# A change to a kernel

A Trainium2 kernel in Tile. Each change is traced through the code before it is run; then its result is given, and at the end why.

## The inputs

From the reference program:

~~~python
kernel_name = 'mk_adj_resnorm_d2_adj_256_fabafa'
def setup_inputs(seed: int = 0):
    np.random.seed(seed)
    _w = jnp.asarray
    def _rec_inputs():
        import jax
        import jax.numpy as jnp
        _gk = jax.random.key(seed)
        x = -0.0002928 + 1 * jax.random.normal(jax.random.fold_in(_gk, 1), (16, 1024, 256), jnp.float32)
        _a = jax.random.bernoulli(jax.random.fold_in(_gk, 2), 0.03125, (1024, 1024))
        _a = jnp.logical_or(_a, jnp.swapaxes(_a, -1, -2))
        _a = jnp.logical_or(_a, jnp.eye(1024, dtype=bool))
        _af = _a.astype(jnp.float32)
        _af = _af * jax.random.uniform(jax.random.fold_in(_gk, 3), (1024, 1024), jnp.float32, 0.05, 5.06092)
        adj = _af
        return x, adj
    x, adj = _rec_inputs()
    def _L0_gnn_setup():
        import jax, jax.numpy as jnp
        import numpy as np
        HEADS = 4
        key = jax.random.key(seed)
        k1, k2, k3 = jax.random.split(key, 3)
        B, N, C = (16, 1024, 256)
        x = jax.random.normal(k1, (B, N, C), dtype=jnp.float32)
        para = jnp.ones((1, C, 32, 32), dtype=jnp.float32)
        adj = jax.random.normal(k2, (N, N), dtype=jnp.float32)
        kv_w = jax.random.normal(k3, (C, 2 * C), dtype=jnp.float32) * 0.02
        return {'x': x, 'para': para, 'adj': adj, 'kv_w': kv_w}
    _L0_gnn_all = _L0_gnn_setup()
    _L0_gnn_in = {k: v for k, v in _L0_gnn_all.items() if k in ('para', 'kv_w', )}
    del _L0_gnn_all
    def _L1_gnn_setup():
        import jax, jax.numpy as jnp
        import numpy as np
        EPS = 1e-05
        def _batchnorm(x, gamma, beta):
            mu = jnp.mean(x, axis=0)
            var = jnp.var(x, axis=0)
            return (x - mu) * jax.lax.rsqrt(var + EPS) * gamma + beta
        key = jax.random.key(seed)
        ks = jax.random.split(key, 4)
        b, n, d, h, o = (32, 2048, 256, 512, 256)
        features = jax.random.normal(ks[0], (b, n, d), dtype=jnp.float32)
        A = jax.random.uniform(ks[1], (n, n), dtype=jnp.float32)
        lim1 = float(np.sqrt(6.0 / (d + h)))
        W1 = jax.random.uniform(ks[2], (h, d), minval=-lim1, maxval=lim1, dtype=jnp.float32)
        b1 = jnp.zeros((h,), jnp.float32)
        lim2 = float(np.sqrt(6.0 / (h + o)))
        W2 = jax.random.uniform(ks[3], (o, h), minval=-lim2, maxval=lim2, dtype=jnp.float32)
        b2 = jnp.zeros((o,), jnp.float32)
        g1 = jnp.ones((h,), jnp.float32)
        be1 = jnp.zeros((h,), jnp.float32)
        g2 = jnp.ones((o,), jnp.float32)
        be2 = jnp.zeros((o,), jnp.float32)
        return {'features': features, 'A': A, 'W1': W1, 'b1': b1, 'g1': g1, 'be1': be1, 'W2': W2, 'b2': b2, 'g2': g2, 'be2': be2}
    _L1_gnn_all = _L1_gnn_setup()
    _L1_gnn_in = {k: v for k, v in _L1_gnn_all.items() if k in ('W1', 'b1', 'g1', 'be1', 'W2', 'b2', 'g2', 'be2', )}
    del _L1_gnn_all
    return {
        "x": x,
        "adj": adj,
        "L0_gnn_para": _L0_gnn_in["para"],
        "L0_gnn_kv_w": _L0_gnn_in["kv_w"],
        "L1_gnn_W1": _L1_gnn_in["W1"],
        "L1_gnn_b1": _L1_gnn_in["b1"],
        "L1_gnn_g1": _L1_gnn_in["g1"],
        "L1_gnn_be1": _L1_gnn_in["be1"],
        "L1_gnn_W2": _L1_gnn_in["W2"],
        "L1_gnn_b2": _L1_gnn_in["b2"],
        "L1_gnn_g2": _L1_gnn_in["g2"],
        "L1_gnn_be2": _L1_gnn_in["be2"],
    }
~~~

## The kernel

This version passes the check below. Parts that the changes do not touch are left out, as marked.

~~~python
from contextlib import ExitStack
import numpy as np
import concourse.bass as bass
import concourse.tile as tile
from concourse import mybir
from concourse.masks import make_identity
from concourse._compat import with_exitstack
F32 = mybir.dt.float32
I32 = mybir.dt.int32
AF = mybir.ActivationFunctionType
ALU = mybir.AluOpType
AX = mybir.AxisListType
PSUM = bass.MemoryType.PSUM
DRAM = bass.MemoryType.DRAM
P = 128
HALF = 512
EPS = 1e-5
DEN_LIMIT = 1e25
@with_exitstack
def general_path(
    ctx: ExitStack,
    tc: tile.TileContext,
# ... lines 23 to 35 left out
):
    nc = tc.nc
    B, N, C = x.shape
    H = 4
    D = C // H
    NCH = N // P
    CC = C // P
    FH = W1.shape[0]
    HC = FH // P
    scale = float((1.0 + 1e-06) / (np.sqrt(D) + 1e-06))
    const = ctx.enter_context(tc.tile_pool(name="g_const", bufs=1))
    small = ctx.enter_context(tc.tile_pool(name="g_small", bufs=4))
    dram = ctx.enter_context(tc.tile_pool(name="g_scratch", bufs=1, space=DRAM))
    ps_s = ctx.enter_context(tc.tile_pool(name="g_ps_s", bufs=2, space=PSUM))
    ps_t = ctx.enter_context(tc.tile_pool(name="g_ps_t", bufs=2, space=PSUM))
    ps_o = ctx.enter_context(tc.tile_pool(name="g_ps_o", bufs=2, space=PSUM))
    def tile_s(name):
        return ps_s.tile([P, N], F32, tag="s", name=name)
    def tile_t(name):
        return ps_t.tile([P, HALF], F32, tag="t", name=name)
    def tile_o(name):
        return ps_o.tile([P, D], F32, tag="o", name=name)
    x1_d = [dram.tile([P, NCH, C], F32, tag=f"x1_{b}", name=f"x1_{b}") for b in range(B)]
    h_d = [dram.tile([P, HC, N], F32, tag=f"h_{b}", name=f"h_{b}") for b in range(B)]
    ident = const.tile([P, P], F32, name="ident")
    make_identity(nc, ident)
    mean_w = const.tile([P, P], F32, name="mean_w")
    nc.gpsimd.memset(mean_w, 1.0 / C)
    ones = const.tile([P, 1], F32, name="ones")
    nc.gpsimd.memset(ones, 1.0)
    mhalf = const.tile([P, NCH], F32, name="mhalf")
    nc.gpsimd.memset(mhalf, -0.5)
    def rsqrt(dst, src, eps):
        n = dst.shape[1]
        if eps:
            nc.gpsimd.tensor_scalar(dst, src, eps, None, ALU.add)
            src = dst
        nc.gpsimd.tensor_tensor(dst, src, mhalf[:, :n], ALU.pow)
    def layernorm(t, name):
        st = small.tile([P, NCH, 6], F32, tag="ln_st", name=f"st_{name}")
        mv = small.tile([P, NCH, 2], F32, tag="ln_mv", name=f"mv_{name}")
        rstd = small.tile([P, NCH], F32, tag="ln_rs", name=f"rs_{name}")
        for n in range(NCH):
            nc.vector.bn_stats(st[:, n, :], t[:, n, :])
            nc.vector.bn_aggr(mv[:, n, :], st[:, n, :])
        rsqrt(rstd, mv[:, :, 1], EPS)
        for n in range(NCH):
            nc.vector.tensor_scalar(
                t[:, n, :], t[:, n, :], mv[:, n, 0:1], rstd[:, n : n + 1], ALU.subtract, ALU.mult
            )
    cols = {}
    def load_columns():
        for name, src, k in (
            ("b1", b1, HC), ("g1", g1, HC), ("be1", be1, HC),
            ("b2", b2, CC), ("g2", g2, CC), ("be2", be2, CC),
        ):
            cols[name] = const.tile([P, k], F32, name=f"col_{name}")
            nc.gpsimd.dma_start(cols[name], src.rearrange("(k p) -> p k", p=P))
    w1T = const.tile([P, CC, FH], F32, name="w1T")
    w2T = const.tile([P, HC, C], F32, name="w2T")
    graph = ExitStack()
    adj_pool = graph.enter_context(tc.tile_pool(name="g_adj", bufs=1))
    adj_s = adj_pool.tile([P, NCH, N], F32, name="adj_s")
    with (
        tc.tile_pool(name="g_l0c", bufs=1) as l0c,
        tc.tile_pool(name="g_xp", bufs=3) as xp,
        tc.tile_pool(name="g_xTp", bufs=2) as xTp,
        tc.tile_pool(name="g_crp", bufs=1) as crp,
        tc.tile_pool(name="g_wgp", bufs=NCH) as wgp,
        tc.tile_pool(name="g_qkv", bufs=2) as qkv,
        tc.tile_pool(name="g_pp", bufs=3) as pp,
        tc.tile_pool(name="g_ptp", bufs=3) as ptp,
    ):
        para_s = l0c.tile([P, CC, N], F32, name="para_s")
        kvw_s = l0c.tile([P, CC, 2 * C], F32, name="kvw_s")
        st = {}
        def load_x(b):
            t = xp.tile([P, NCH, C], F32, tag="x", name=f"x_{b}")
            nc.sync.dma_start(t, x[b].rearrange("(n p) c -> p n c", p=P))
            st[b] = {"x": t}
# ... lines 116 to 120 left out
        def prologue(b):
            s = st[b]
            xt = s["x"]
            steps = []
            def step(f, *a):
                steps.append((f, a))
            def begin():
                s["xT"] = xTp.tile([P, CC, N], F32, tag="xT", name=f"xT_{b}")
                csum = small.tile([P, NCH], F32, tag="csum", name=f"csum_{b}")
                nc.vector.tensor_reduce(csum, xt, AX.X, ALU.add)
                s["ncol"] = small.tile([P, NCH], F32, tag="ncol", name=f"ncol_{b}")
                nc.vector.tensor_scalar(s["ncol"], csum, -1.0 / C, None, ALU.mult)
            def transpose_x(c, half):
                pt = tile_t(f"pxT_{b}_{c}_{half}")
                for j in range(4):
                    nc.tensor.transpose(
                        pt[:, j * P : (j + 1) * P], xt[:, 4 * half + j, c * P : (c + 1) * P], ident
                    )
                nc.vector.tensor_copy(s["xT"][:, c, half * HALF : (half + 1) * HALF], pt)
            def row_means():
                ps = tile_s(f"pcr_{b}")
                for half in range(2):
                    hs = slice(half * HALF, (half + 1) * HALF)
                    for c in range(CC):
                        nc.tensor.matmul(
                            ps[:, hs], mean_w, s["xT"][:, c, hs], start=(c == 0), stop=(c == CC - 1)
                        )
                s["crow"] = crp.tile([P, N], F32, tag="crow", name=f"crow_{b}")
                nc.scalar.copy(s["crow"], ps)
            def weights(n):
                w = wgp.tile([P, N], F32, tag="wg", name=f"wg_{b}_{n}")
                nc.scalar.activation(w, s["crow"], AF.Abs, bias=s["ncol"][:, n : n + 1])
                nc.scalar.activation(w, w, AF.Tanh, scale=0.5)
                nc.vector.scalar_tensor_tensor(
                    w, w, 1.0, adj_s[:, n, :], op0=ALU.subtract, op1=ALU.mult
                )
                s["wg", n] = w
            def graph_mm(c, part):
                if part == 0:
                    s["pg"] = tile_s(f"pg_{b}_{c}")
                    if c == 0:
                        s["qT"] = qkv.tile([P, CC, N], F32, tag="qT", name=f"qT_{b}")
                ps = s["pg"]
                for n in range(4 * part, 4 * part + 4):
                    for half in range(2):
                        hs = slice(half * HALF, (half + 1) * HALF)
                        nc.tensor.matmul(
                            ps[:, hs], xt[:, n, c * P : (c + 1) * P], s["wg", n][:, hs],
                            start=(n == 0), stop=(n == NCH - 1),
                        )
                if part == 1:
                    q = s["qT"][:, c, :]
                    nc.vector.scalar_tensor_tensor(
                        q, ps, -scale, para_s[:, c, :], op0=ALU.mult, op1=ALU.mult
                    )
                    nc.scalar.activation(q, q, AF.Relu)
            def keys(kc):
                if kc == 0:
                    s["kT"] = qkv.tile([P, CC, N], F32, tag="kT", name=f"kT_{b}")
                ps = tile_s(f"pk_{b}_{kc}")
                for c in range(CC):
                    for half in range(2):
                        hs = slice(half * HALF, (half + 1) * HALF)
                        nc.tensor.matmul(
                            ps[:, hs], kvw_s[:, c, kc * P : (kc + 1) * P], s["xT"][:, c, hs],
                            start=(c == 0), stop=(c == CC - 1),
                        )
                nc.scalar.copy(s["kT"][:, kc, :], ps)
            def values(pair):
                if pair == 0:
                    s["v"] = qkv.tile([P, NCH, C], F32, tag="v", name=f"v_{b}")
                pt = tile_t(f"pv_{b}_{pair}")
                for j in range(2):
                    n = 2 * pair + j
# ... lines 195 to 213 left out
            for c in range(CC):
                for part in range(2):
                    step(graph_mm, c, part)
            return steps
        units = [(b, h, n) for b in range(B) for h in range(H) for n in range(NCH)]
        A = {}
        def scores(i):
            b, h, n = units[i]
            r = slice((h % 2) * D, (h % 2) * D + D)
            qT, kT = st[b]["qT"], st[b]["kT"]
            ps = tile_s(f"ps_{i}")
            for half in range(2):
                hs = slice(half * HALF, (half + 1) * HALF)
                nc.tensor.matmul(
                    ps[:, hs], qT[r, h // 2, n * P : (n + 1) * P], kT[r, h // 2, hs],
                    start=True, stop=True,
                )
            nmax = small.tile([P, 1], F32, tag="nmax", name=f"nmax_{i}")
            nc.vector.tensor_reduce(nmax, ps, AX.X, ALU.max, negate=True)
            p = pp.tile([P, N], F32, tag="p", name=f"p_{i}")
            den = small.tile([P, 1], F32, tag="den", name=f"den_{i}")
            nc.scalar.activation(p, ps, AF.Exp, bias=nmax, scale=1.0, accum_out=den)
            rden = small.tile([P, 1], F32, tag="rden", name=f"rden_{i}")
            nc.vector.reciprocal(rden, den)
            A[i] = {"p": p, "rden": rden}
        def transpose_p(i):
            p = A[i]["p"]
            pT = ptp.tile([P, NCH, P], F32, tag="pT", name=f"pT_{i}")
            for half in range(2):
                pt = tile_t(f"ppT_{i}_{half}")
                for j in range(4):
                    m = 4 * half + j
# ... lines 246 to 249 left out
                if half == 0:
                    nc.vector.tensor_copy(dst, pt)
                else:
                    nc.scalar.copy(dst, pt)
            A[i]["pT"] = pT
        def outputs(i):
            b, h, n = units[i]
            s, a = st[b], A.pop(i)
            po = tile_o(f"po_{i}")
            hs = slice(h * D, (h + 1) * D)
            for m in range(NCH):
                nc.tensor.matmul(
                    po, a["pT"][:, m, :], s["v"][:, m, hs], start=(m == 0), stop=(m == NCH - 1)
                )
            xs = s["x"][:, n, hs]
            nc.vector.scalar_tensor_tensor(xs, po, a["rden"], xs, op0=ALU.mult, op1=ALU.add)
            if h == H - 1 and n == NCH - 1:
                layernorm(s["x"], f"l0_{b}")
                nc.gpsimd.dma_start(x1_d[b], s["x"])
                del st[b]
# ... lines 270 to 293 left out
    def transpose_weights(src, dst, rows, colsn, pool):
        t = pool.tile([P, rows // P, colsn], F32, name=f"wl_{rows}")
        nc.sync.dma_start(t, src.rearrange("(r p) c -> p r c", p=P))
        for c in range(colsn // P):
            pt = tile_t(f"pw_{rows}_{c}")
            for r in range(rows // P):
                nc.tensor.transpose(pt[:, r * P : (r + 1) * P], t[:, r, c * P : (c + 1) * P], ident)
            nc.vector.tensor_copy(dst[:, c, :], pt[:, :rows])
    bn1_st = const.tile([P, HC, 2 * B, 6], F32, name="bn1_st")
    bn2_st = const.tile([P, CC, 2 * B, 6], F32, name="bn2_st")
    with (
        tc.tile_pool(name="g_wl", bufs=1) as wl,
        tc.tile_pool(name="g_ah", bufs=1) as ah,
        tc.tile_pool(name="g_x1p", bufs=3) as x1p,
        tc.tile_pool(name="g_aggp", bufs=2) as aggp,
        tc.tile_pool(name="g_hp", bufs=2) as hp,
    ):
        transpose_weights(W1, w1T, FH, C, wl)
        transpose_weights(W2, w2T, C, FH, wl)
        rows = ah.tile([P, NCH], F32, name="rows")
        diag = ah.tile([P, NCH], F32, name="diag")
        deg = ah.tile([P, NCH], F32, name="deg")
        dinv = ah.tile([P, NCH], F32, name="dinv")
        scr = ah.tile([P, P], F32, name="scr")
        ahT = ah.tile([P, NCH, N], F32, name="ahT")
        for n in range(NCH):
# ... lines 320 to 324 left out
            nc.vector.tensor_reduce(rows[:, n : n + 1], adj_s[:, n, :], AX.X, ALU.add)
        pcol = tile_o("pcol")
        for m in range(NCH):
            for n in range(NCH):
                nc.tensor.matmul(
                    pcol[:, m : m + 1], adj_s[:, n, m * P : (m + 1) * P], ones,
                    start=(n == 0), stop=(n == NCH - 1),
                )
# ... lines 333 to 337 left out
        for m in range(NCH):
            for half in range(2):
                pt = tile_t(f"pah_{m}_{half}")
                for j in range(4):
                    nc.tensor.transpose(
# ... lines 343 to 348 left out
        def aggregate(b):
            xt = x1p.tile([P, NCH, C], F32, tag="x1", name=f"x1l_{b}")
            nc.sync.dma_start(xt, x1_d[b])
            t = aggp.tile([P, CC, N], F32, tag="agg", name=f"agg_{b}")
            for c in range(CC):
                ps = tile_s(f"pagg_{b}_{c}")
                for m in range(NCH):
                    for half in range(2):
                        hs = slice(half * HALF, (half + 1) * HALF)
                        nc.tensor.matmul(
                            ps[:, hs], xt[:, m, c * P : (c + 1) * P], ahT[:, m, hs],
# ... lines 360 to 363 left out
        def linear1(b):
            t = agg.pop(b)
            ht = hp.tile([P, HC, N], F32, tag="h", name=f"hw_{b}")
            for k in range(HC):
                ps = tile_s(f"ph_{b}_{k}")
                for c in range(CC):
                    for half in range(2):
                        hs = slice(half * HALF, (half + 1) * HALF)
                        nc.tensor.matmul(
                            ps[:, hs], w1T[:, c, k * P : (k + 1) * P], t[:, c, hs],
# ... lines 374 to 387 left out
    def batchnorm_coeffs(stats, gamma, k, name):
        mv = const.tile([P, k, 2], F32, name=f"{name}_mv")
        sg = const.tile([P, k], F32, name=f"{name}_sg")
        for j in range(k):
            nc.vector.bn_aggr(mv[:, j, :], stats[:, j].rearrange("p a s -> p (a s)"))
        rsqrt(sg, mv[:, :, 1], EPS)
        nc.vector.tensor_mul(sg, sg, gamma)
        return mv, sg
    with tc.tile_pool(name="g_o2p", bufs=1) as o2p:
        o2T = [
            o2p.tile([P, CC, N], F32, tag=f"o2_{b}", name=f"o2_{b}") for b in range(B)
        ]
        with tc.tile_pool(name="g_hl", bufs=3) as hl:
            mv1, sg1 = batchnorm_coeffs(bn1_st, cols["g1"], HC, "bn1")
            for b in range(B):
                ht = hl.tile([P, HC, N], F32, tag="hl", name=f"hl_{b}")
# ... lines 404 to 412 left out
                for c in range(CC):
                    ps = tile_s(f"po2_{b}_{c}")
                    for k in range(HC):
                        for half in range(2):
                            hs = slice(half * HALF, (half + 1) * HALF)
                            nc.tensor.matmul(
                                ps[:, hs], w2T[:, k, c * P : (c + 1) * P], ht[:, k, hs],
# ... lines 420 to 429 left out
        with tc.tile_pool(name="g_fin", bufs=4) as fin:
            mv2, sg2 = batchnorm_coeffs(bn2_st, cols["g2"], CC, "bn2")
            for b in range(B):
                xt = fin.tile([P, NCH, C], F32, tag="xf", name=f"xf_{b}")
# ... lines 434 to 440 left out
                for pair in range(NCH // 2):
                    pt = tile_t(f"pf_{b}_{pair}")
                    for j in range(2):
                        n = 2 * pair + j
# ... lines 445 to 471 left out
):
    nc = tc.nc
    B, N, C = x.shape
    H = 4
    D = C // H
    NCH = N // P
    CC = C // P
    FH = W1.shape[0]
    HC = FH // P
    scale = float((1.0 + 1e-06) / (np.sqrt(D) + 1e-06))
    const = ctx.enter_context(tc.tile_pool(name="const", bufs=1))
    small = ctx.enter_context(tc.tile_pool(name="small", bufs=4))
    dram = ctx.enter_context(tc.tile_pool(name="scratch", bufs=1, space=DRAM))
    ps_s = ctx.enter_context(tc.tile_pool(name="ps_s", bufs=2, space=PSUM))
    ps_t = ctx.enter_context(tc.tile_pool(name="ps_t", bufs=2, space=PSUM))
    ps_o = ctx.enter_context(tc.tile_pool(name="ps_o", bufs=2, space=PSUM))
    def tile_s(name):
        return ps_s.tile([P, N], F32, tag="s", name=name)
    def tile_t(name):
        return ps_t.tile([P, HALF], F32, tag="t", name=name)
    def tile_o(name):
        return ps_o.tile([P, HALF], F32, tag="o", name=name)
    x1_d = [dram.tile([P, NCH, C], F32, tag=f"x1_{b}", name=f"x1_{b}") for b in range(B)]
    c_d = [dram.tile([1, N], F32, tag=f"c_{b}", name=f"c_{b}") for b in range(B)]
    den_d = [dram.tile([2, HALF], F32, tag=f"den_{g}", name=f"den_{g}") for g in range(B * H)]
    h_d = [dram.tile([P, HC, N], F32, tag=f"h_{b}", name=f"h_{b}") for b in range(B)]
    ident = const.tile([P, P], F32, name="ident")
    make_identity(nc, ident)
    ones = const.tile([P, D], F32, name="ones")
    nc.gpsimd.memset(ones, 1.0)
    mhalf = const.tile([P, NCH], F32, name="mhalf")
    nc.gpsimd.memset(mhalf, -0.5)
    def rsqrt(dst, src, eps):
        n = dst.shape[1]
        if eps:
            nc.gpsimd.tensor_scalar(dst, src, eps, None, ALU.add)
            src = dst
        nc.gpsimd.tensor_tensor(dst, src, mhalf[:, :n], ALU.pow)
    def layernorm(t, name):
        st = small.tile([P, NCH, 6], F32, tag="ln_st", name=f"st_{name}")
        mv = small.tile([P, NCH, 2], F32, tag="ln_mv", name=f"mv_{name}")
        rstd = small.tile([P, NCH], F32, tag="ln_rs", name=f"rs_{name}")
        for n in range(NCH):
            nc.vector.bn_stats(st[:, n, :], t[:, n, :])
            nc.vector.bn_aggr(mv[:, n, :], st[:, n, :])
        rsqrt(rstd, mv[:, :, 1], EPS)
        for n in range(NCH):
            nc.vector.tensor_scalar(
                t[:, n, :], t[:, n, :], mv[:, n, 0:1], rstd[:, n : n + 1], ALU.subtract, ALU.mult
            )
    cols = {}
    def load_columns():
        for name, src, k in (
            ("b1", b1, HC), ("g1", g1, HC), ("be1", be1, HC),
            ("b2", b2, CC), ("g2", g2, CC), ("be2", be2, CC),
        ):
            cols[name] = const.tile([P, k], F32, name=f"col_{name}")
            nc.gpsimd.dma_start(cols[name], src.rearrange("(k p) -> p k", p=P))
    graph = ExitStack()
    adj_pool = graph.enter_context(tc.tile_pool(name="adj", bufs=1))
    adj_s = adj_pool.tile([P, NCH, N], F32, name="adj_s")
    with (
        tc.tile_pool(name="l0c", bufs=1) as l0c,
        tc.tile_pool(name="xp", bufs=3) as xp,
        tc.tile_pool(name="xTp", bufs=1) as xTp,
        tc.tile_pool(name="crp", bufs=1) as crp,
        tc.tile_pool(name="wgp", bufs=NCH) as wgp,
        tc.tile_pool(name="qkv", bufs=2) as qkv,
        tc.tile_pool(name="pp", bufs=4) as pp,
        tc.tile_pool(name="accp", bufs=2) as accp,
        tc.tile_pool(name="rdp", bufs=1) as rdp,
        tc.tile_pool(name="op", bufs=2) as op,
    ):
        para_s = l0c.tile([P, CC, N], F32, name="para_s")
        kvw_s = l0c.tile([P, CC, 2 * C], F32, name="kvw_s")
        r_all = l0c.tile([P, B * H, 4, 2], F32, name="r_all")
        st = {}
        def load_x(b):
            t = xp.tile([P, NCH, C], F32, tag="x", name=f"x_{b}")
            nc.sync.dma_start(t, x[b].rearrange("(n p) c -> p n c", p=P))
            st[b] = {"x": t}
# ... lines 553 to 557 left out
        def prologue(b):
            s = st[b]
            xt = s["x"]
            first, steps, side = [], [], []
            def step(f, *a):
                steps.append((f, a))
            def begin():
                s["xT"] = xTp.tile([P, CC, N], F32, tag="xT", name=f"xT_{b}")
                csum = small.tile([P, NCH], F32, tag="csum", name=f"csum_{b}")
                nc.vector.tensor_reduce(csum, xt, AX.X, ALU.add)
                s["ccol"] = small.tile([P, NCH], F32, tag="ccol", name=f"ccol_{b}")
                nc.vector.tensor_scalar(s["ccol"], csum, 1.0 / C, None, ALU.mult)
                ncol = small.tile([P, NCH], F32, tag="ncol", name=f"ncol_{b}")
                nc.vector.tensor_scalar(ncol, csum, -1.0 / C, None, ALU.mult)
                nc.sync.dma_start(c_d[b].rearrange("o (n p) -> p (o n)", p=P), ncol)
                s["crow"] = crp.tile([P, N], F32, tag="crow", name=f"crow_{b}")
                nc.sync.dma_start(s["crow"], c_d[b][0].partition_broadcast(P))
            def transpose_x(c, half):
                if c == 0 and half == 0:
                    begin()
                pt = tile_t(f"pxT_{b}_{c}_{half}")
                for j in range(4):
                    nc.tensor.transpose(
                        pt[:, j * P : (j + 1) * P], xt[:, 4 * half + j, c * P : (c + 1) * P], ident
                    )
                nc.vector.tensor_copy(s["xT"][:, c, half * HALF : (half + 1) * HALF], pt)
            def weights_abs(n):
                w = wgp.tile([P, N], F32, tag="wg", name=f"wg_{b}_{n}")
                nc.scalar.activation(w, s["crow"], AF.Abs, bias=s["ccol"][:, n : n + 1])
                s["wg", n] = w
            def weights_tanh(n):
                w = s["wg", n]
                nc.scalar.activation(w, w, AF.Tanh, scale=0.5)
                nc.vector.scalar_tensor_tensor(
                    w, w, 1.0, adj_s[:, n, :], op0=ALU.subtract, op1=ALU.mult
                )
            def graph_mm(c, half, part):
                if part == 0:
                    s["pg"] = tile_t(f"pg_{b}_{c}_{half}")
                    if c == 0 and half == 0:
                        s["qT"] = qkv.tile([P, CC, N], F32, tag="qT", name=f"qT_{b}")
                ps = s["pg"]
                hs = slice(half * HALF, (half + 1) * HALF)
                for n in (2 * part, 2 * part + 1):
                    nc.tensor.matmul(
                        ps, xt[:, n, c * P : (c + 1) * P], s["wg", n][:, hs],
                        start=(n == 0), stop=(n == NCH - 1),
                    )
                if part == 3:
                    q = s["qT"][:, c, hs]
                    nc.vector.scalar_tensor_tensor(
                        q, ps, -scale, para_s[:, c, hs], op0=ALU.mult, op1=ALU.mult
                    )
                    nc.scalar.activation(q, q, AF.Relu)
            def keys(kc, half):
                if kc == 0 and half == 0:
                    s["kT"] = qkv.tile([P, CC, N], F32, tag="kT", name=f"kT_{b}")
                ps = tile_t(f"pk_{b}_{kc}_{half}")
                hs = slice(half * HALF, (half + 1) * HALF)
                for c in range(CC):
                    nc.tensor.matmul(
                        ps, kvw_s[:, c, kc * P : (kc + 1) * P], s["xT"][:, c, hs],
                        start=(c == 0), stop=(c == CC - 1),
                    )
                nc.scalar.copy(s["kT"][:, kc, hs], ps)
            def values(pair):
                if pair == 0:
                    s["v"] = qkv.tile([P, NCH, C], F32, tag="v", name=f"v_{b}")
                pt = tile_t(f"pv_{b}_{pair}")
                for j in range(2):
                    n = 2 * pair + j
                    for c in range(CC):
                        nc.tensor.matmul(
                            pt[:, j * C : (j + 1) * C], s["xT"][:, c, n * P : (n + 1) * P],
                            kvw_s[:, c, C : 2 * C], start=(c == 0), stop=(c == CC - 1),
                        )
                nc.vector.tensor_copy(
                    s["v"][:, 2 * pair : 2 * pair + 2, :].rearrange("p n c -> p (n c)"), pt
                )
            for c in range(CC):
                for half in range(2):
                    first.append((transpose_x, (c, half)))
            for i in range(4):
                step(values, i)
                step(keys, i // 2, i % 2)
            for c in range(CC):
                for half in range(2):
                    for part in range(4):
                        step(graph_mm, c, half, part)
            for n in range(NCH):
                side.append((weights_abs, (n,)))
                side.append((weights_tanh, (n,)))
            return first, steps, side
        PAIRS = H // 2
        units = [
            (b, pr, qh, m) for b in range(B) for pr in range(PAIRS) for qh in range(2)
            for m in range(NCH)
        ]
        PER = PAIRS * 2 * NCH
        A = {}
        G = {}
        def scores(i):
            b, pr, qh, m = units[i]
            qT, kT = st[b]["qT"], st[b]["kT"]
            ps = tile_s(f"ps_{i}")
            for hd in range(2):
                r = slice(hd * D, (hd + 1) * D)
                nc.tensor.matmul(
                    ps[:, hd * HALF : (hd + 1) * HALF], kT[r, pr, m * P : (m + 1) * P],
                    qT[r, pr, qh * HALF : (qh + 1) * HALF], start=True, stop=True,
                )
            p = pp.tile([P, N], F32, tag="p", name=f"p_{i}")
            nc.scalar.activation(p, ps, AF.Exp)
            A[i] = p
        def outputs(i):
            b, pr, qh, m = units[i]
            s, p = st[b], A.pop(i)
            if m == 0:
                G[b, pr, qh] = {
                    "po": tile_o(f"po_{i}"),
                    "acc": accp.tile([P, N], F32, tag="acc", name=f"acc_{i}"),
                }
            g = G[b, pr, qh]
            for hd in range(2):
                h = 2 * pr + hd
                nc.tensor.matmul(
                    g["po"][hd * D : (hd + 1) * D, :], s["v"][:, m, h * D : (h + 1) * D],
                    p[:, hd * HALF : (hd + 1) * HALF], start=(m == 0), stop=(m == NCH - 1),
                )
            if m == 0:
                g["p0"] = p
            elif m == 1:
                nc.vector.tensor_add(g["acc"], g.pop("p0"), p)
            else:
                nc.vector.tensor_add(g["acc"], g["acc"], p)
        def normalise(b, pr, qh):
            g = G[b, pr, qh]
            k = (b * PAIRS + pr) * 2 + qh
            den = tile_t(f"den_{k}")
            for hd in range(2):
                nc.tensor.matmul(
                    den[hd * D : (hd + 1) * D, :], ones,
                    g["acc"][:, hd * HALF : (hd + 1) * HALF], start=True, stop=True,
                )
            row = rdp.tile([P, HALF], F32, tag="drow", name=f"drow_{k}")
            nc.scalar.copy(row, den)
            for hd in range(2):
                nc.sync.dma_start(den_d[k][hd : hd + 1, :], row[hd * D : hd * D + 1, :])
            col = small.tile([P, 4, 2], F32, tag="dcol", name=f"dcol_{k}")
            for hd in range(2):
                nc.sync.dma_start(
                    col[:, :, hd], den_d[k][hd : hd + 1, :].rearrange("o (n p) -> p (o n)", p=P)
                )
            nc.vector.reciprocal(r_all[:, k], col)
            g["oT"] = op.tile([P, HALF], F32, tag="oT", name=f"oT_{k}")
            nc.scalar.copy(g["oT"], g["po"])
        def residual(b, pr, qh):
            g, s = G.pop((b, pr, qh)), st[b]
            k = (b * PAIRS + pr) * 2 + qh
            pt = tile_t(f"poT_{k}")
            for j in range(4):
                nc.tensor.transpose(
                    pt[:, j * P : (j + 1) * P], g["oT"][:, j * P : (j + 1) * P], ident
                )
            o = rdp.tile([P, 4, 2, D], F32, tag="o", name=f"o_{k}")
            nc.vector.tensor_mul(
                o, pt.rearrange("p (n h d) -> p n h d", h=2, d=D),
                r_all[:, k].unsqueeze(3).to_broadcast([P, 4, 2, D]),
            )
            xs = s["x"][:, 4 * qh : 4 * qh + 4, pr * P : (pr + 1) * P]
            nc.gpsimd.tensor_tensor(xs, xs, o.rearrange("p n h d -> p n (h d)"), ALU.add)
            if pr == PAIRS - 1 and qh == 1:
                layernorm(s["x"], f"l0_{b}")
                nc.gpsimd.dma_start(x1_d[b], s["x"])
                del st[b]
        def run(fs, k):
            for f, a in fs[:k]:
                f(*a)
            del fs[:k]
        BURST = 2
        bursts = [range(i, i + BURST) for i in range(0, len(units), BURST)]
        PERB = PER // BURST
        with tc.manual_schedule(engines={mybir.EngineType.PE}):
            load_x(1)
            first, steps, side = prologue(0)
            run(first, 4)
            while steps:
                run(side, 4)
                run(steps, 2)
            next_first, next_steps, next_side = prologue(1)
            run(next_first, 4)
            full, cols64 = {}, {}
            def back(j):
                run(cols64.get(j, []), 9)
                for i in bursts[j]:
                    outputs(i)
                b, pr, qh, m = units[bursts[j][-1]]
                if m == NCH - 1:
                    cols64.setdefault(j + 1, []).append((normalise, (b, pr, qh)))
                    full.setdefault(j + 5, []).append((residual, (b, pr, qh)))
            for j in range(len(bursts)):
                b, u = j // PERB, j % PERB
                for i in bursts[j]:
                    scores(i)
                if u == 0:
                    steps, side = next_steps, next_side
                    next_first, next_steps, next_side = [], [], []
                run(full.get(j, []), 9)
                if u == 5 and b + 2 < B:
                    load_x(b + 2)
                    next_first, next_steps, next_side = prologue(b + 2)
                run(side, 3)
                run(steps, 1 + u % 2)
                if u >= 10:
                    run(next_first, 1)
                if u == PERB - 1:
                    run(steps, 99)
                if j:
                    back(j - 1)
            j = len(bursts)
            back(j - 1)
            for k in range(j, j + 6):
                run(cols64.get(k, []), 9)
                run(full.get(k, []), 9)
        top = l0c.tile([P, 2], F32, name="top")
        nc.vector.tensor_reduce(top[:, 0:1], r_all, AX.XYZ, ALU.max)
        nc.vector.tensor_reduce(top[:, 1:2], r_all, AX.XYZ, ALU.min)
        nc.vector.tensor_scalar(top[:, 0:1], top[:, 0:1], DEN_LIMIT, None, ALU.is_le)
        nc.vector.tensor_scalar(top[:, 1:2], top[:, 1:2], 1.0 / DEN_LIMIT, None, ALU.is_ge)
        pgood = tile_o("pgood")
        nc.tensor.matmul(pgood[0:1, 0:2], ones[:, 0:1], top, start=True, stop=True)
        good = l0c.tile([1, 1], F32, name="good")
        nc.vector.tensor_reduce(good, pgood[0:1, 0:2], AX.X, ALU.add)
        goodi = l0c.tile([1, 1], I32, name="goodi")
        nc.vector.tensor_copy(goodi, good)
        nc.gpsimd.dma_start(good_d, goodi)
    wt = ctx.enter_context(tc.tile_pool(name="wt", bufs=1, side="right"))
    w1T = wt.tile([P, CC, FH], F32, name="w1T")
    w2T = wt.tile([P, HC, C], F32, name="w2T")
    def transpose_weights(src, dst, rows, colsn, pool):
        t = pool.tile([P, rows // P, colsn], F32, name=f"wl_{rows}")
        nc.sync.dma_start(t, src.rearrange("(r p) c -> p r c", p=P))
        for c in range(colsn // P):
            pt = tile_t(f"pw_{rows}_{c}")
            for r in range(rows // P):
                nc.tensor.transpose(pt[:, r * P : (r + 1) * P], t[:, r, c * P : (c + 1) * P], ident)
            nc.vector.tensor_copy(dst[:, c, :], pt[:, :rows])
    bn1_st = const.tile([P, HC, 2 * B, 6], F32, name="bn1_st")
    bn2_st = const.tile([P, CC, 2 * B, 6], F32, name="bn2_st")
    with (
        tc.tile_pool(name="wl", bufs=1) as wl,
        tc.tile_pool(name="ah", bufs=1) as ah,
        tc.tile_pool(name="x1p", bufs=3) as x1p,
        tc.tile_pool(name="aggp", bufs=2) as aggp,
        tc.tile_pool(name="hp", bufs=2) as hp,
    ):
        transpose_weights(W1, w1T, FH, C, wl)
        transpose_weights(W2, w2T, C, FH, wl)
        rows = ah.tile([P, NCH], F32, name="rows")
        diag = ah.tile([P, NCH], F32, name="diag")
        deg = ah.tile([P, NCH], F32, name="deg")
        dinv = ah.tile([P, NCH], F32, name="dinv")
        scr = ah.tile([P, P], F32, name="scr")
        ahT = ah.tile([P, NCH, N], F32, name="ahT")
        for n in range(NCH):
            blk = adj_s[:, n, n * P : (n + 1) * P]
            nc.vector.tensor_add(blk, blk, ident)
            nc.vector.scalar_tensor_tensor(
                scr, blk, 1.0, ident, op0=ALU.mult, op1=ALU.mult, accum_out=diag[:, n : n + 1]
            )
            nc.vector.tensor_reduce(rows[:, n : n + 1], adj_s[:, n, :], AX.X, ALU.add)
        pcol = tile_o("pcol")
        for m in range(NCH):
            for n in range(NCH):
                nc.tensor.matmul(
                    pcol[:, m : m + 1], adj_s[:, n, m * P : (m + 1) * P], ones[:, 0:1],
                    start=(n == 0), stop=(n == NCH - 1),
                )
        nc.vector.tensor_add(deg, pcol[:, :NCH], rows)
        nc.vector.tensor_sub(deg, deg, diag)
        rsqrt(dinv, deg, 0.0)
        for n in range(NCH):
            nc.vector.tensor_scalar(adj_s[:, n, :], adj_s[:, n, :], dinv[:, n : n + 1], None, ALU.mult)
        for m in range(NCH):
            for half in range(2):
                pt = tile_t(f"pah_{m}_{half}")
                for j in range(4):
                    nc.tensor.transpose(
                        pt[:, j * P : (j + 1) * P], adj_s[:, 4 * half + j, m * P : (m + 1) * P], ident
                    )
                nc.vector.tensor_scalar(
                    ahT[:, m, half * HALF : (half + 1) * HALF], pt, dinv[:, m : m + 1], None, ALU.mult
                )
        agg = {}
        def aggregate(b):
            xt = x1p.tile([P, NCH, C], F32, tag="x1", name=f"x1l_{b}")
            nc.sync.dma_start(xt, x1_d[b])
            t = aggp.tile([P, CC, N], F32, tag="agg", name=f"agg_{b}")
            for c in range(CC):
                ps = tile_s(f"pagg_{b}_{c}")
                for m in range(NCH):
                    for half in range(2):
                        hs = slice(half * HALF, (half + 1) * HALF)
                        nc.tensor.matmul(
                            ps[:, hs], xt[:, m, c * P : (c + 1) * P], ahT[:, m, hs],
# ... lines 863 to 866 left out
        def linear1(b):
            t = agg.pop(b)
            ht = hp.tile([P, HC, N], F32, tag="h", name=f"hw_{b}")
            for k in range(HC):
                ps = tile_s(f"ph_{b}_{k}")
                for c in range(CC):
                    for half in range(2):
                        hs = slice(half * HALF, (half + 1) * HALF)
                        nc.tensor.matmul(
                            ps[:, hs], w1T[:, c, k * P : (k + 1) * P], t[:, c, hs],
# ... lines 877 to 890 left out
    def batchnorm_coeffs(stats, gamma, beta, k, name):
        mv = const.tile([P, k, 2], F32, name=f"{name}_mv")
        sg = const.tile([P, k], F32, name=f"{name}_sg")
        sh = const.tile([P, k], F32, name=f"{name}_sh")
        for j in range(k):
            nc.vector.bn_aggr(mv[:, j, :], stats[:, j].rearrange("p a s -> p (a s)"))
        rsqrt(sg, mv[:, :, 1], EPS)
        nc.vector.tensor_mul(sg, sg, gamma)
        nc.vector.tensor_mul(sh, mv[:, :, 0], sg)
        nc.vector.tensor_sub(sh, beta, sh)
        return sg, sh
    with (
        tc.tile_pool(name="o2p", bufs=1) as o2p,
        tc.tile_pool(name="fin", bufs=3) as fin,
    ):
        o2T = [
            o2p.tile([P, CC, N], F32, tag=f"o2_{b}", name=f"o2_{b}") for b in range(B)
        ]
        xf = {}
        def load_x1(b):
            xf[b] = fin.tile([P, NCH, C], F32, tag="xf", name=f"xf_{b}")
            nc.sync.dma_start(xf[b], x1_d[b])
        with tc.tile_pool(name="hl", bufs=2) as hl:
            sg1, sh1 = batchnorm_coeffs(bn1_st, cols["g1"], cols["be1"], HC, "bn1")
            for b in range(B):
                ht = hl.tile([P, HC, N], F32, tag="hl", name=f"hl_{b}")
# ... lines 917 to 922 left out
                for c in range(CC):
                    ps = tile_s(f"po2_{b}_{c}")
                    for k in range(HC):
                        for half in range(2):
                            hs = slice(half * HALF, (half + 1) * HALF)
                            nc.tensor.matmul(
                                ps[:, hs], w2T[:, k, c * P : (c + 1) * P], ht[:, k, hs],
# ... lines 930 to 942 left out
        def residual2(b):
# ... lines 944 to 949 left out
            st = small.tile([P, NCH, 6], F32, tag="ln_st", name=f"st_l1_{b}")
            mv = small.tile([P, NCH, 2], F32, tag="ln_mv", name=f"mv_l1_{b}")
            for pair in range(NCH // 2):
                pt = tile_t(f"pf_{b}_{pair}")
                for j in range(2):
                    n = 2 * pair + j
# ... lines 956 to 965 left out
            rstd = small.tile([P, NCH], F32, tag="ln_rs", name=f"rs_l1_{b}")
            rsqrt(rstd, mv[:, :, 1], EPS)
            nmr = small.tile([P, NCH], F32, tag="ln_nm", name=f"nm_l1_{b}")
# ... lines 969 to 972 left out
        def finish(b, rstd, nmr):
            xt = xf.pop(b)
            for n in range(NCH):
                nc.scalar.activation(
                    xt[:, n, :], xt[:, n, :], AF.Identity,
                    bias=nmr[:, n : n + 1], scale=rstd[:, n : n + 1],
                )
            nc.gpsimd.dma_start(out[b].rearrange("(n p) c -> p n c", p=P), xt)
        before = None
        for b in range(B):
            if b not in xf:
                load_x1(b)
            now = residual2(b)
            if before is not None:
                finish(b - 1, *before)
            before = now
        finish(B - 1, *before)
def kernel_body(tc: tile.TileContext, *args):
    with tc.tile_pool(name="flag", bufs=1, space=DRAM) as flag:
        good_d = flag.tile([1, 1], I32, name="good_d")
        fast_path(tc, *args, good_d)
        good = tc.nc.values_load(good_d[0:1, 0:1], min_val=0, max_val=2 * P)
        with tc.If(good < 2 * P):
            general_path(tc, *args)
_INS = [
# ... lines 998 to 1000 left out
_OUTS = [((16, 1024, 256), "float32")]
def kernel(**inputs):
# ... lines 1003 to 1009 left out
    for name in _INS:
        a = _np.ascontiguousarray(inputs[name])
        arrays[f"in_{name}_dram"] = a
        args.append(nc.dram_tensor(f"in_{name}_dram", a.shape, _mybir.dt.from_np(a.dtype), kind="ExternalInput").ap())
    for i, (shape, dtype) in enumerate(_OUTS):
        dt = _mybir.dt.from_np(_np.dtype(dtype))
        args.append(nc.dram_tensor(f"out_{i}_dram", shape, dt, kind="ExternalOutput").ap())
# ... lines 1017 to 1021 left out
~~~

## The check

Each version is built for the chip and then run in the instruction-level simulator with its race detector on. The run must end, and the outputs must be finite and agree with the reference within bounds. A version can fail by a data race, a semaphore race, a deadlock, NaN or inf, wrong values, a read of memory that it has not written, or a refusal by the build. The simulator fills memory that was never written with NaN and refuses most reads of bytes that still belong to an earlier tile. Tile gives a tile its slot at its first write; tiles of one tag take their slots in the order in which the code first writes them, while other ready work may be reordered; a deadlock over slots is found when the kernel is built.

## Change 1, to the kernel above

~~~diff
--- before.py
+++ after.py
@@ -660,12 +660,14 @@
             b, pr, qh, m = units[i]
             qT, kT = st[b]["qT"], st[b]["kT"]
             ps = tile_s(f"ps_{i}")
-            for hd in range(2):
-                r = slice(hd * D, (hd + 1) * D)
-                nc.tensor.matmul(
-                    ps[:, hd * HALF : (hd + 1) * HALF], kT[r, pr, m * P : (m + 1) * P],
-                    qT[r, pr, qh * HALF : (qh + 1) * HALF], start=True, stop=True,
-                )
+            for kh in range(2):
+                for hd in range(2):
+                    r = slice(hd * D, (hd + 1) * D)
+                    ks = slice(m * P + kh * D, m * P + (kh + 1) * D)
+                    nc.tensor.matmul(
+                        ps[kh * D : (kh + 1) * D, hd * HALF : (hd + 1) * HALF], kT[r, pr, ks],
+                        qT[r, pr, qh * HALF : (qh + 1) * HALF], start=True, stop=True,
+                    )
             p = pp.tile([P, N], F32, tag="p", name=f"p_{i}")
             nc.scalar.activation(p, ps, AF.Exp)
             A[i] = p
@@ -674,33 +676,43 @@
             s, p = st[b], A.pop(i)
             if m == 0:
                 G[b, pr, qh] = {
-                    "po": tile_o(f"po_{i}"),
+                    "po": [tile_o(f"po_{i}_{kh}") for kh in range(2)],
                     "acc": accp.tile([P, N], F32, tag="acc", name=f"acc_{i}"),
                 }
             g = G[b, pr, qh]
             for hd in range(2):
                 h = 2 * pr + hd
-                nc.tensor.matmul(
-                    g["po"][hd * D : (hd + 1) * D, :], s["v"][:, m, h * D : (h + 1) * D],
-                    p[:, hd * HALF : (hd + 1) * HALF], start=(m == 0), stop=(m == NCH - 1),
-                )
+                for kh in range(2):
+                    r = slice(kh * D, (kh + 1) * D)
+                    nc.tensor.matmul(
+                        g["po"][kh][hd * D : (hd + 1) * D, :], s["v"][r, m, h * D : (h + 1) * D],
+                        p[r, hd * HALF : (hd + 1) * HALF], start=(m == 0), stop=(m == NCH - 1),
+                    )
             if m == 0:
                 g["p0"] = p
             elif m == 1:
                 nc.vector.tensor_add(g["acc"], g.pop("p0"), p)
             else:
                 nc.vector.tensor_add(g["acc"], g["acc"], p)
+            if m == NCH - 1:
+                k = (b * PAIRS + pr) * 2 + qh
+                g["oT"] = op.tile([P, HALF], F32, tag="oT", name=f"oT_{k}")
+                nc.scalar.copy(g["oT"], g["po"][0])
+                nc.vector.tensor_add(g["oT"], g["po"][1], g["oT"])
         def normalise(b, pr, qh):
             g = G[b, pr, qh]
             k = (b * PAIRS + pr) * 2 + qh
-            den = tile_t(f"den_{k}")
+            den = [tile_t(f"den_{k}_{kh}") for kh in range(2)]
             for hd in range(2):
-                nc.tensor.matmul(
-                    den[hd * D : (hd + 1) * D, :], ones,
-                    g["acc"][:, hd * HALF : (hd + 1) * HALF], start=True, stop=True,
-                )
+                for kh in range(2):
+                    r = slice(kh * D, (kh + 1) * D)
+                    nc.tensor.matmul(
+                        den[kh][hd * D : (hd + 1) * D, :], ones[r, :],
+                        g["acc"][r, hd * HALF : (hd + 1) * HALF], start=True, stop=True,
+                    )
             row = rdp.tile([P, HALF], F32, tag="drow", name=f"drow_{k}")
-            nc.scalar.copy(row, den)
+            nc.scalar.copy(row, den[0])
+            nc.vector.tensor_add(row, den[1], row)
             for hd in range(2):
                 nc.sync.dma_start(den_d[k][hd : hd + 1, :], row[hd * D : hd * D + 1, :])
             col = small.tile([P, 4, 2], F32, tag="dcol", name=f"dcol_{k}")
@@ -709,8 +721,6 @@
                     col[:, :, hd], den_d[k][hd : hd + 1, :].rearrange("o (n p) -> p (o n)", p=P)
                 )
             nc.vector.reciprocal(r_all[:, k], col)
-            g["oT"] = op.tile([P, HALF], F32, tag="oT", name=f"oT_{k}")
-            nc.scalar.copy(g["oT"], g["po"])
         def residual(b, pr, qh):
             g, s = G.pop((b, pr, qh)), st[b]
             k = (b * PAIRS + pr) * 2 + qh
@@ -734,6 +744,7 @@
             for f, a in fs[:k]:
                 f(*a)
             del fs[:k]
+        FULL = {1: 4, 4: 4, 6: 4, 9: 4, 11: 4, 14: 4}
         BURST = 2
         bursts = [range(i, i + BURST) for i in range(0, len(units), BURST)]
         PERB = PER // BURST
@@ -746,38 +757,40 @@
                 run(steps, 2)
             next_first, next_steps, next_side = prologue(1)
             run(next_first, 4)
-            full, cols64 = {}, {}
+            full, quarter = {}, {}
             def back(j):
-                run(cols64.get(j, []), 9)
                 for i in bursts[j]:
                     outputs(i)
                 b, pr, qh, m = units[bursts[j][-1]]
                 if m == NCH - 1:
-                    cols64.setdefault(j + 1, []).append((normalise, (b, pr, qh)))
-                    full.setdefault(j + 5, []).append((residual, (b, pr, qh)))
+                    quarter.setdefault(j + 2, []).append((normalise, (b, pr, qh)))
+                    k = j + 4
+                    while k % PERB not in FULL:
+                        k += 1
+                    full.setdefault(k, []).append((residual, (b, pr, qh)))
             for j in range(len(bursts)):
                 b, u = j // PERB, j % PERB
                 for i in bursts[j]:
                     scores(i)
+                run(quarter.get(j, []), 9)
                 if u == 0:
                     steps, side = next_steps, next_side
                     next_first, next_steps, next_side = [], [], []
-                run(full.get(j, []), 9)
                 if u == 5 and b + 2 < B:
                     load_x(b + 2)
                     next_first, next_steps, next_side = prologue(b + 2)
                 run(side, 3)
-                run(steps, 1 + u % 2)
-                if u >= 10:
-                    run(next_first, 1)
-                if u == PERB - 1:
-                    run(steps, 99)
+                if u in FULL:
+                    run(full.get(j, []), 9)
+                    run(steps, FULL[u])
+                    if u >= 9:
+                        run(next_first, 1 if u < 12 else 2)
                 if j:
                     back(j - 1)
             j = len(bursts)
             back(j - 1)
-            for k in range(j, j + 6):
-                run(cols64.get(k, []), 9)
+            for k in range(j, j + 8):
+                run(quarter.get(k, []), 9)
                 run(full.get(k, []), 9)
         top = l0c.tile([P, 2], F32, name="top")
         nc.vector.tensor_reduce(top[:, 0:1], r_all, AX.XYZ, ALU.max)
~~~

### Trace

1. Hunks, in diff order.
- `scores`: two matmuls become four; `ps` (tag "s") is written in 64-partition by 512-column blocks, keys sliced by `ks`.
- `outputs`: `po` becomes two tiles of tag "o"; the contraction is split over rows `r`; the `oT` evacuation (tag "oT") moves here, with an added `tensor_add`.
- `normalise`: `den` becomes two tiles of tag "t", summed into `row`; the `oT` copy is removed.
- `FULL`: six positions of value 4.
- Schedule: `normalise` at j+2, `residual` at the next FULL position from j+4, new counts for `steps` and `next_first`, `run(steps, 99)` removed, tail of 8.

Constants: N=1024, D=64, NCH=8, PER=32, PERB=16, 256 bursts.

2. `scores`, values and banks. The stationary `kT[r, pr, ks]` is [64,64]; the output lands on partitions kh*64 onward, so key m*128+kh*64+i sits on partition kh*64+i, as before. All four blocks are written before the Exp. Can two row tiles hit one bank? The Trainium skill, PSUM — Partial Sum Buffer, states that different row tiles must not write one bank at once, while column tiles may. Row tile is hd (rows 0 or 64), and `hd * HALF` selects the bank: 512 fp32 is 2 KiB. Each bank of `ps` sees one row position only. Closed.

3. `outputs` and `normalise`, banks. Row tile is kh; `g["po"][kh]` and `den[kh]` give each its own live tile, hence its own bank. The hd groups use partitions 0-63 and 64-127, different quadrants, so `start=(m == 0)` of hd=1 leaves the bits of hd=0 alone. `s["v"][r, ...]` and `p[r, ...]` start on the same partition, as do `ones[r, :]` and `g["acc"][r, ...]`. The two `tensor_add`s take one PSUM input each. The sums over both halves equal the old contraction.

4. Tag "o", 2 slots, both now held by one group. Release needs only `nc.scalar.copy(g["oT"], g["po"][0])` and the add, written at m=7 before the next group's m=0 matmul. These need an "oT" slot (bufs=2): `oT_k` needs `residual` of group k-2 done.

5. Schedule of one batch. Groups end at burst u=3,7,11,15; `back(j)` runs at the end of iteration j+1.
- End 3: `oT` at iteration 4, `normalise` 5, k=7 steps to `residual` 9.
- End 7: `oT` 8, `normalise` 9, `residual` 11.
- End 11: `oT` 12, `normalise` 13, k=15 steps to next u=1.
- End 15: `oT` next 0, `normalise` next 1, k=19 steps to next u=4.

"oT" slots: at iteration 4 the previous batch's last `residual` ran earlier in that iteration, and the third one at u=1. At 8, the slot of the previous last group is free. At 12, `residual` 9 freed it. At next 0, `residual` 11 freed it. No cycle. "acc" (bufs=2): first written at m=1, in `back` of iteration 5 for the second group; the group two back was normalised at u=1. Closed. Tail: 251 gives k=257, 255 gives `normalise` 257, `residual` 260, all in `range(256, 264)`; at 257 the `normalise` is of the last group and the `residual` of the third, normalised at 253.

6. Step counts. `steps` holds 8 + 16 = 24; six positions of 4 give 24, so dropping `run(steps, 99)` loses nothing. `next_first` runs 1+1+2 = 4 at u=9, 11, 14. `side` holds 16 and runs 3 per iteration: 0-2 at u=0, 3-5 at u=1, 6-8 at u=2, 9-11 at u=3, 12-14 at u=4, 15 at u=5. `graph_mm` starts at u=6, after all `wg` are written. u=1 runs values 0, keys (0,0), values 1, keys (0,1); u=4 the rest; u=6, 9, 11, 14 run one whole four-part `pg` group each. `qT` is complete at u=14, before `scores` of the next batch.

7. Tag "t", 2 slots, and `den` now takes both. Is any "t" tile held open across a `normalise`? `pg` opens and closes inside one `run(steps, 4)`, its reader at `part == 3` included. `normalise` runs at u=1, 5, 9, 13, before that iteration's `full` and `steps`. Every earlier "t" tile has its readers written before. At u=9: `den` pair, `poT`, `pg`, `pxT` in turn. `poT` is read by `tensor_mul` needing `r_all[:, k]` of a group normalised at u=5. At u=1, `poT` is of the group normalised at 13; at u=4, at 1; at u=11, at 9. Each producer precedes its consumer in PE order.

8. "xT", bufs=1. `begin()` for b+2 runs at u=9; readers of `xT_{b+1}` are `values` and `keys` at u=1 and 4. Closed. "crow", bufs=1: readers `weights_abs` finish by u=4; the new write is at u=9.

9. "x", bufs=3. `load_x(b+2)` at u=5 needs `x_{b-1}` released. Its last `residual`, `layernorm` and store run at u=4 of batch b, one iteration earlier; its `graph_mm` readers ended long before. `del st[b-1]` at u=4 follows the last `outputs` of b-1 at u=0. Fits.

10. Does `residual` overwrite `x` before `graph_mm` reads it? `graph_mm` of b+1 runs during batch b, done at u=14; the first `residual` of b+1 is at u=9 of batch b+1. `csum` and the transposes read earlier still.

11. "qT", "kT", "v", bufs=2. `v_{b+1}` is first written at u=1 of batch b and needs `v_{b-1}` released; its last reader is `outputs` in `back` at u=0. `kT_{b+1}` and `qT_{b+1}` need `scores` of b-1, ended at u=15. "wg" (8 slots): `weights_abs` for b+1 at u=0 needs `graph_mm` of b, whose last group ran at u=14 of the batch before. Closed.

12. First and last batches. Batch 0: `steps` come from `prologue(1)`, whose transposes ran before the loop; `full` is empty at u=1 and 4. Batch 14: no `prologue(16)`, so batch 15 has empty lists. "p" (bufs=4): `scores` of j writes two while those of j-1 are unread; `p0` is consumed at m=1 in the same burst. Unchanged pattern, four live.

13. Neighbours across tiles. `scores` of consecutive units write different slots or wait on the Exp reader of the slot. A `den[0]` write at row 0 follows an earlier "t" tile in that bank only after its reader on another engine released it. The in-place adds on `row` and `oT` follow a ScalarE copy, which Tile orders. The load lines 553 to 557 are left out and untouched. No SBUF tile is added; PSUM stays 4+2+2 banks.

14. Weighing. No fault is found in the printed lines. The riskiest new accesses are the row-split matmuls into PSUM, closed by `g["po"][kh]` and `den[kh]`, and the double hold on tag "t", closed by `FULL[u]` of 4 keeping each `pg` group whole. The forecast is a pass.

Verdict before the run: it passes the check (chance of passing: 80 in 100).

### Result

The version passed the check. It also gave the right result on a Trainium2 chip.

## Why change 1 passed

A near version deadlocked:

~~~text
DeadlockException: Deadlock detected!
Tile x_3_1328 (needed by I-1329, InstDMACopy from kernel.py::551) is waiting for a slot of tag 'x' of pool 'xp' (bufs=3); all of that tag's slots are held by x_0_233, x_1_252, x_2_647.
Tile wg_2_0_1070 (needed by I-1071, InstActivation from kernel.py::586) is waiting for a slot of tag 'wg' of pool 'wgp' (bufs=8); all of that tag's slots are held by wg_1_0_455, wg_1_1_459, wg_1_2_477, wg_1_3_525, wg_1_4_529, wg_1_5_557, wg_1_6_599, wg_1_7_603.
Tile den_2_1_945 (needed by I-947, InstMatmult from kernel.py::709) is waiting for a slot of tag 't' of pool 'ps_t' (bufs=2); all of that tag's slots are held by den_2_0_944, pg_1_1_0_882.
[cut]
~~~

From that version to this one:

~~~diff
--- before.py
+++ after.py
@@ -745,4 +745,5 @@
                 f(*a)
             del fs[:k]
+        FULL = {1: 4, 4: 4, 6: 4, 9: 4, 11: 4, 14: 4}
         BURST = 2
         bursts = [range(i, i + BURST) for i in range(0, len(units), BURST)]
@@ -764,5 +765,8 @@
                 if m == NCH - 1:
                     quarter.setdefault(j + 2, []).append((normalise, (b, pr, qh)))
-                    full.setdefault(j + 4, []).append((residual, (b, pr, qh)))
+                    k = j + 4
+                    while k % PERB not in FULL:
+                        k += 1
+                    full.setdefault(k, []).append((residual, (b, pr, qh)))
             for j in range(len(bursts)):
                 b, u = j // PERB, j % PERB
@@ -777,14 +781,14 @@
                     next_first, next_steps, next_side = prologue(b + 2)
                 run(side, 3)
-                if u % 2:
+                if u in FULL:
                     run(full.get(j, []), 9)
-                    run(steps, 3)
+                    run(steps, FULL[u])
                     if u >= 9:
-                        run(next_first, 1)
+                        run(next_first, 1 if u < 12 else 2)
                 if j:
                     back(j - 1)
             j = len(bursts)
             back(j - 1)
-            for k in range(j, j + 6):
+            for k in range(j, j + 8):
                 run(quarter.get(k, []), 9)
                 run(full.get(k, []), 9)
~~~

The tightest place is tag 't' of `ps_t` (bufs=2). `normalise` now takes both slots, `den[0]` and `den[1]`, at u=1, 5, 9 and 13, so no other 't' tile may be open then. A `pg` tile stays open over four `graph_mm` steps, and its reader comes at `part == 3`.

The rule comes from the code and the message. PE order is fixed by `tc.manual_schedule`, so a tile that PE writes first cannot take a slot whose release needs later PE work.

`steps` holds 8 + 16 = 24 entries, with `pg` groups at 8-11, 12-15, 16-19 and 20-23. `run(steps, FULL[u])` takes 4 at a time, so each group opens and closes in one call (u=6, 9, 11, 14).

The near version ran `run(steps, 3)` under `if u % 2:`. At u=11 it wrote entries 15-17, opening `pg_1_1_0` with two parts done. At u=13, `run(quarter.get(j, []), 9)` came before entries 18-19. `den_2_0_944` took the free slot, and `den_2_1_945` waited on `pg_1_1_0_882`, whose remaining matmuls stood behind it on PE. The message names these tiles. The waits of `wg_2_0_1070` and `x_3_1328` likely follow: their slots need the unfinished `graph_mm` and the last `residual` of batch 0.

The kernel before the change split `pg` groups as well, but `den` took one slot, so an open `pg` left room.

The trace in hindsight. Steps 6 and 7 decided it: six positions of 4 cover the 24 `steps`, and each `pg` group closes inside one `run(steps, FULL[u])`, so both 't' slots can be released before `normalise`. The near version's message confirms that this was the real risk. The pass settles the slot orders of steps 4, 5, 8, 9 and 11. The right result on the chip agrees with the bank argument of steps 2 and 3, which rests on the row-tile rule of the Trainium skill, PSUM — Partial Sum Buffer. Step 13 named the left-out load lines and rested nothing on them.

To carry over. When a change makes one step take every slot of a PSUM tag under a fixed PE order, list by loop position each tile of that tag that stays open across calls. Check that the step counts close it before that step is written.
